# Two transformer layers: masked attention, channel mixing, cross-attention and routed experts

A Trainium2 kernel in raw Bass, and a series of changes to it. Each change is traced through the code, then its result is given.

Each engine runs its own hand-ordered block, and a job list gives each of its uses of a PSUM place (S0 to S3, T0, T1, A, M) a turn: `claim` waits for earlier jobs of that place to be emptied, `filled` and `emptied` increment its `full` and `free` counts. Layer 0 runs in 18 slots, with much of its other work placed beside the scores by `EARLY0` and `LATE0`. Cross-attention then runs in 16 units of four heads: the tensor engine computes scores by query in banks 4 and 5, `LEAD` heads ahead, for the vector engine's maxima, and scores by key in banks 0 to 3, with mask and negated maxima added, for the scalar engine's exponentials. `weigh`, `copy_out`, `turn_out` and `normalise` turn these into outputs, while `BESIDE1` lists what runs beside each (unit, head). Tokens are then scattered into per-expert bins in DRAM, and a pipeline of expert steps produces the result.

## The inputs

The reference program's inputs, by name, type and shape:

~~~text
x: float32 [4, 256, 128]
ctx_1024: float32 [4, 512, 128]
mask_BxSxS2_bf1: bool [4, 256, 512]
mask_Bx1xSxS2_ik1: int32 [4, 1, 256, 512]
L0_xattn_Wq: float32 [128, 128]
L0_xattn_Wkv: float32 [128, 256]
L0_xattn_Wo: float32 [128, 128]
L0_ffn_W_r: float32 [128, 128]
L0_ffn_W_k: float32 [128, 128]
L0_ffn_W_v: float32 [128, 128]
L0_ffn_mu_r: float32 [128]
L0_ffn_mu_k: float32 [128]
L1_xattn_wQ_w: float32 [128, 128]
L1_xattn_wQ_b: float32 [128]
L1_xattn_wK_w: float32 [128, 128]
L1_xattn_wK_b: float32 [128]
L1_xattn_wV_w: float32 [128, 128]
L1_xattn_wV_b: float32 [128]
L1_xattn_wO_w: float32 [128, 128]
L1_xattn_wO_b: float32 [128]
L1_ffn_router_w: float32 [8, 128]
L1_ffn_gate_w: float32 [8, 352, 128]
L1_ffn_up_w: float32 [8, 352, 128]
L1_ffn_down_w: float32 [8, 128, 352]
~~~

## The kernel

This version passes the check below. Parts that the changes do not touch are left out, as marked.

~~~python
import concourse.bass as bass
from concourse import mybir
from contextlib import ExitStack
F32 = mybir.dt.float32
BF16 = mybir.dt.bfloat16
I32 = mybir.dt.int32
U32 = mybir.dt.uint32
ALU = mybir.AluOpType
ACT = mybir.ActivationFunctionType
AX_X = mybir.AxisListType.X
P = 128
B, SQ, SK, D = 4, 256, 512, 128
QT, KT = SQ // P, SK // P
TILES = B * QT
TOK = B * SQ
H0, D0 = 2, 64
H1, D1 = 16, 8
SPLIT = 3
ROWS = SPLIT * SPLIT * D1
GH = 4
GROUPS = H1 // GH
UNITS = B * GROUPS
MROWS = 2 * GH
R = MROWS + ROWS
E, I = 8, 352
ITILES = [(0, 128), (128, 128), (256, 96)]
HALF = P // 2
PHASE_BATCHES = (range(B // 2), range(B // 2, B))
PHASE_TOK = tuple(SQ * len(bs) for bs in PHASE_BATCHES)
PHASE_STEPS = tuple((E + (n - E) // HALF + 1) // 2 for n in PHASE_TOK)
PHASE_AT = (0, PHASE_STEPS[0])
STEPS = sum(PHASE_STEPS)
BIN_HALVES = tuple(n // HALF for n in PHASE_TOK)
BINS_ROWS = tuple(HALF * (E * n + 2 * k - n) for n, k in zip(BIN_HALVES, PHASE_STEPS))
EXPERT = 2 * I + 3 * D
STAGES = 7
STAGES_SOONER = 3
BIG = float(2 ** 32)
EPS = 1e-5
VW = D1 + 1
ROW = 2 * D + 1
NO_TOKEN = 1 << 20
YBUFS = 8
W_SIZES = [("Wq0", 128), ("Wk0", 128), ("Wv0", 128), ("Wo0", 256), ("Wr", 128), ("Wk", 128), ("Wv", 128),
           ("wQ", 128), ("wK", 128), ("wV", 128), ("wO", 128), ("router", E), ("mu_r", 1), ("mu_k", 1),
           ("bQ", 1), ("bK", 1), ("bV", 128), ("bO", 128)]
W_FIRST = 3 * 128
C_SIZES = [("ident", 128), ("tri", 128), ("rank8", 64), ("floor8", 64), ("thresholds", E * BIN_HALVES[0]), ("upto", 64), ("bins", QT * E),
           ("ids", TILES), ("row0", PHASE_STEPS[0]), ("slot_tile", 2 * PHASE_STEPS[0] * E)]
C_FIRST = 128
# ... lines 51 to 56 left out
WCOL, WTOT = columns(W_SIZES)
CCOL, CTOT = columns(C_SIZES)
N0 = B * H0 * QT
SLOTS = N0 + 2
PLACE = {name: "A" for name in ("lnT", "q", "PV", "l2T", "rr", "vv", "l3T", "wO", "nT", "lg")}
PLACE |= {name: "M" for name in ("k0_", "wo", "kk", "fm", "oT", "pos", "Q")}
PLACE |= {name: "T" for name in ("v0_", "K", "V")}
MOVED = {}
AHEAD = 2
EARLY_AT = {"Q": 13, "parts": 13, "n0": -7, "q": -5, "k0_": -5, "PV": 5, "kk": 9, "wo": 6, "s2": 6, "n2": 7, "fm": 8, "n3": 12, "l2T": 8}
LATE_AT = {"k2": 9, "V": 4, "l3T": 12, "s0": -8, "rr": 9, "lnT": -6, "v0_": 2, "vv": 11, "s3": 11, "K": 3}
def beside0(offsets, extra):
    out = {u: list(extra.get(u, ())) for u in range(SLOTS)}
    for name, at in offsets.items():
        for b in range(AHEAD if at < 0 else 0, B):
            if 0 <= 4 * b + at < SLOTS:
                out[4 * b + at].append((name, b))
    return out
EARLY0 = beside0(EARLY_AT, {2: [("mix", 0)]})
LATE0 = beside0(LATE_AT, {5: [("c1k", 0)], 7: [("c1", 0)], 9: [("c1k", 1)], 10: [("c1", 1)], 13: [("c1k", 2), ("c1", 2)],
                          14: [("c1k", 3), ("c1", 3)]})
FIRST_Q = {15: (0, 4), 16: (4, 8), 17: (8, 12)}
LEAD = 6
BINS_FILLED_AT = {(2, 0): 0, (8, 0): 1}
BESIDE1 = {
    (0, 0): [("wo", 3)], (0, 1): [("s2", 3)], (0, 2): [("vv", 2)],
    (1, 0): [("s3", 2), ("n2", 3)], (1, 1): [("n3", 2)], (1, 2): [("l3T", 2)], (1, 3): [("l2T", 3)],
    (2, 1): [("Q", 2)], (2, 2): [("rr", 3)],
    (3, 0): [("parts", 2)], (3, 1): [("kk", 3)],
    (4, 0): [("k2", 3)], (4, 1): [("fm", 3)], (4, 2): [("vv", 3)],
# ... lines 87 to 94 left out
BESIDE2 = {(0, 0): [("oT", 3)], (0, 2): [("wO", 3), ("s4", 3)], (1, 0): [("n4", 3)], (1, 2): [("nT", 3)], (2, 0): [("lg", 3), ("hot", 3)],
           (2, 2): [("pos", 3)], (3, 0): [("tabA", 1)], (3, 2): [("tabB", 1)]}
ROWS_SOONER = PHASE_STEPS[0]
ROWS_IN_AT = {4: (8, 9), 5: (10,), 6: (11, 12), 7: (13,), 8: (14,), 9: (15,)}
def experts_parts():
    return [(s, part) for s in range(-2, STEPS + 1) for part in range(3)]
def phase_of(b):
    return b // len(PHASE_BATCHES[0])
def scores_at(u):
    return (u + 4, u + 5) if u % 2 == 0 and u + 4 < N0 else ()
def jobs_in_order():
    jobs = [("lnT0", "A"), ("k0_0", "M"), ("q0", "A")] + [(f"S{v}", f"S{v}") for v in range(4)]
    jobs += [("lnT1", "A"), ("k0_1", "M"), ("q1", "A")]
# ... lines 108 to 111 left out
            jobs.append((f"T{u}", f"T{u % 2}"))
        jobs += [(f"{n}{b}", PLACE[n].replace("T", f"T{(u + 1) % 2}")) for n, b in LATE0[u] if n in PLACE]
        jobs += [(f"QS{n}", f"S{n % 4}") for n in range(*FIRST_Q.get(u, (0, 0)))]
    jobs.append(("X0", "M"))
    for u in range(UNITS):
        for j in range(GH):
            if j == 1 and u >= 1:
                jobs.append((f"W{u - 1}", "A"))
            if j == 2 and u + 1 < UNITS:
                jobs.append((f"X{u + 1}", "M"))
            if j == 3 and u >= 1:
                jobs.append((f"O{u - 1}", "M"))
            jobs += [(f"{n}{b}", MOVED.get((n, b), PLACE[n])) for n, b in BESIDE1.get((u, j), []) if n in PLACE]
    jobs += [(f"W{UNITS - 1}", "A"), (f"O{UNITS - 1}", "M")]
    for at in experts_parts():
        jobs += [(f"{n}{b}", "M") for n, b in BESIDE2.get(at, []) if n in PLACE]
    return jobs
def placed(jobs):
    used, out = {}, {}
    for name, at in jobs:
# ... lines 132 to 134 left out
JOBS, JOBS_AT = placed(jobs_in_order())
# ... lines 136 to 143 left out
NORM = {name: k + 1 for k, name in enumerate(norms_in_order())}
SCALED_BY_POOL = {("n3", 2), ("n2", 3), ("n3", 3), ("n4", 0), ("n4", 1), ("n4", 2)}
NORM_OF = {"n0": "s0", "n2": "s2", "n3": "s3", "n4": "s4"}
def build(nc, x_d, ctxT_d, m0_d, m1_d, m1k_d, w_d, moe_d, c_d, sel_d, out_d):
    scrK = nc.dram_tensor("k_parts_dram", (B, SPLIT, P, SK), BF16, kind="Internal").ap()
    scrQ = nc.dram_tensor("q_parts_dram", (B, SPLIT, P, SQ), BF16, kind="Internal").ap()
    bins_d = [nc.dram_tensor(f"binned{ph}_dram", (n, ROW), F32, kind="Internal").ap() for ph, n in enumerate(BINS_ROWS)]
    with ExitStack() as ctx:
        def sb(name, shape, dt=F32):
            return ctx.enter_context(nc.sbuf_tensor(name, shape, dt))[:]
        def sem(name):
            return ctx.enter_context(nc.semaphore(name))
        ps = ctx.enter_context(nc.psum_tensor("banks", [P, 8, 512], F32))[:]
        PLACES = {f"S{k}": ps[:, k, :] for k in range(4)} | {f"T{k}": ps[:, 4 + k, :] for k in range(2)}
        PLACES |= {"A": ps[:, 6, :], "M": ps[:, 7, :]}
        k_raw = sb("k_region", [P, 16384])
        q_raw = sb("q_region", [P, 8192])
        p_raw = sb("p_region", [P, 8192])
        c_raw = sb("ctx_region", [P, 2048])
        m0b = sb("mask0_bias", [P, TILES * SK], BF16)
        m1b = sb("mask1_bias", [P, TILES, SK], BF16)
# ... lines 165 to 188 left out
        omu = sb("one_minus_mu", [P, 2])
        mn0 = sb("min0", [P, N0])
        den0 = sb("sum0", [P, N0])
        rd0 = sb("inv_sum0", [P, N0])
        mx1 = sb("max1", [P, 2, QT, GH])
        nm1 = sb("neg_max1_parts", [P, 2, QT, 2, GH], BF16)
        rden = sb("inv_sum1", [P, 2, QT, GH])
        def W(name):
            return w[:, WCOL[name][0]:WCOL[name][1]]
        def C(name):
            return cst[:, CCOL[name][0]:CCOL[name][1]]
        def x(t):
            return row[:, t, D:2 * D]
        def ln(t):
            return row[:, t, 0:D]
# ... lines 204 to 243 left out
        ln0_done, ln2_done, ln3_done, ln4_done = sem("ln0_done"), sem("ln2_done"), sem("ln3_done"), sem("ln4_done")
        dve_step = sem("dve_step")
        half_set, var_ready, rstd_ready = sem("half_set"), sem("var_ready"), sem("rstd_ready")
        m0_conv, m1_conv, m1k_conv = sem("m0_conv"), sem("m1_conv"), sem("m1k_conv")
        exp0 = sem("exp0")
        k_part, k_split, k_wr = sem("k_part"), sem("k_split"), sem("k_wr")
        q_split, q_wr = sem("q_split"), sem("q_wr")
        k_in = [sem(f"k_in{b}") for b in range(B)]
        q_in = [sem(f"q_in{b}") for b in range(B)]
        kact_done = sem("kact_done")
        xb_done = sem("xb_done")
        vones = sem("values_ones")
        nm_hi, rd_done = sem("neg_max1_high"), sem("inv_sum1_done")
        sq_ready, sq_used = sem("score_q_ready"), sem("score_q_used")
        negmax1 = sem("negmax1")
        st_ready, exp1 = sem("score_k_ready"), sem("exp1")
        moe_w_in, blank_set, ids_set = sem("moe_w_in"), sem("blank_set"), sem("ids_set")
        bins_blank = [sem(f"bins_blank{ph}") for ph in range(2)]
        staged = [sem(f"staged{r}") for r in range(STAGES)]
        onehot_done, slot_done, experts_done = sem("onehot_done"), sem("slot_done"), sem("experts_done")
        rows_done = sem("rows_done")
# ... lines 265 to 271 left out
        def bank(job):
            return PLACES[JOBS[job][0]]
        def half(job):
            return bank(job)[:, 0:SQ]
        def claim(eng, job):
            k, before = JOBS[job]
            if before:
                eng.wait_ge(free[k], before)
        def arrived(eng, job):
            k, before = JOBS[job]
            eng.wait_ge(full[k], before + 1)
        def filled(ins, job):
            ins.then_inc(full[JOBS[job][0]], 1)
        def emptied(ins, job):
            ins.then_inc(free[JOBS[job][0]], 1)
        def copied(eng, job):
            k, before = JOBS[job]
            eng.wait_ge(free[k], before + 1)
        def pipeline(step, first=-2, end=STEPS + 1):
            for s in range(first, end):
                step(s, s % 2, lambda n: 0 <= n < STEPS)
        @block.sync
        def _(sp):
            def rows_of(b):
                return x_d.rearrange("(t p) c -> p t c", p=P)[:, QT * b:QT * (b + 1), :]
            def context(b):
                sp.dma_start(c_raw[:, b * SK:(b + 1) * SK], ctxT_d[:, b * SK:(b + 1) * SK]).then_inc(ctx_in[b], 16)
            sp.dma_start(row[:, 0:QT, D:2 * D], rows_of(0)).then_inc(x_in[0], 16)
            sp.dma_start(ident, c_d[:, 0:C_FIRST]).then_inc(ident_in, 16)
# ... lines 301 to 311 left out
            def keys_out(b):
                sp.wait_ge(k_split, b + 1)
                sp.dma_start(scrK[b].rearrange("i p n -> p i n"), k_parts[:, b % 2, :, :]).then_inc(k_wr, 16)
            def keys_back(b):
                sp.wait_ge(k_wr, 16 * (b + 1))
                sp.dma_start(k_raw[0:MROWS, b * 4096:(b + 1) * 4096].rearrange("p (u n) -> p u n", u=GROUPS),
                             sel_d[0:MROWS, :].unsqueeze(1).broadcast_to([MROWS, GROUPS, GH * SK // 2])).then_inc(k_in[b], 16)
                sp.dma_start(kst[MROWS:R, b * H1 * SK:(b + 1) * H1 * SK],
                             scrK[b].rearrange("i (d h) n -> (i d) (h n)", h=H1).unsqueeze(1)
                             .broadcast_to([SPLIT * D1, SPLIT, H1 * SK])).then_inc(k_in[b], 16)
            def queries_out(b):
                sp.dma_start(q_raw[0:MROWS, b * 2048:(b + 1) * 2048].rearrange("p (u n) -> p u n", u=2),
                             sel_d[MROWS:2 * MROWS, :].unsqueeze(1).broadcast_to([MROWS, 2, 1024])).then_inc(q_in[b], 16)
                sp.wait_ge(q_split, b + 1)
                sp.dma_start(scrQ[b].rearrange("j p n -> p j n"), q_parts).then_inc(q_wr, 16)
                sp.wait_ge(q_wr, 16 * (b + 1))
                for i in range(SPLIT):
                    at = MROWS + i * SPLIT * D1
                    sp.dma_start(qst[at:at + SPLIT * D1, b * H1 * SQ:(b + 1) * H1 * SQ],
                                 scrQ[b].rearrange("j (d h) n -> d j (h n)", h=H1)).then_inc(q_in[b], 16)
            keys_out(0)
            keys_back(0)
            keys_out(1)
            keys_back(1)
            keys_out(2)
            arrived(sp, f"S{N0 - 1}")
            sp.wait_ge(m0_conv, TILES - QT)
            queries_out(0)
            keys_out(3)
            sp.wait_ge(m1_conv, B)
            keys_back(2)
            arrived(sp, f"PV{B - 1}")
            queries_out(1)
            sp.wait_ge(m1k_conv, B)
            keys_back(3)
            queries_out(2)
            queries_out(3)
            sp.wait_ge(st_ready, 2 * GROUPS * GH)
            sp.dma_start(moe_w[:, 0:7 * EXPERT], moe_d[:, 0:7 * EXPERT]).then_inc(moe_w_in, 16)
            sp.wait_ge(st_ready, 3 * GROUPS * GH)
            sp.dma_start(moe_w[:, 7 * EXPERT:], moe_d[:, 7 * EXPERT:]).then_inc(moe_w_in, 16)
            second = {}
            def whose(ph, steps):
                lo = PHASE_STEPS[ph] + steps[0] - PHASE_AT[ph]
                _, r = nc.values_load_multi_w_load_instructions(experts[ph][:, lo:lo + len(steps)], engines=[sp.engine], min_val=0,
                                                                max_val=E - 1,
# ... lines 358 to 368 left out
            whose(0, range(STAGES_SOONER, PHASE_STEPS[0]))
            sp.wait_ge(st_ready, UNITS * GH)
            for s in range(STAGES_SOONER, PHASE_STEPS[0]):
                weights_in(s)
# ... lines 373 to 381 left out
        def _(pool):
            g = nc.gpsimd
            def inverse_root(what, b):
                pool.wait_ge(var_ready, NORM[what, b])
                ts = slice(QT * b, QT * (b + 1))
                g.tensor_tensor(rstd[:, ts], veps[:, ts], mhalf[:, ts], ALU.pow).then_inc(rstd_ready, 1)
                kind = {"s2": "n2", "s3": "n3", "s4": "n4"}.get(what)
                if (kind, b) in SCALED_BY_POOL:
                    pool.wait_ge(rstd_ready, NORM[what, b])
                    for t in range(QT * b, QT * (b + 1)):
                        last = g.tensor_scalar(ln(t), x(t), mv[:, t, 0:1], rstd[:, t:t + 1], ALU.subtract, ALU.mult)
                    last.then_inc({"n2": ln2_done, "n3": ln3_done, "n4": ln4_done}[kind], 1)
            def mask0(t):
                c = slice(t * SK, (t + 1) * SK)
                pool.wait_ge(m0_in[t // QT], 16)
                g.tensor_scalar(m0b[:, c], m0u[:, c], 1.0, -3.4e38, ALU.subtract, ALU.mult).then_inc(m0_conv, 1)
            def split_keys(b):
                f, p = k_rest, k_parts[:, b % 2]
                copied(pool, f"K{b}")
                if b >= 2:
                    pool.wait_ge(k_wr, 16 * (b - 1))
                g.tensor_copy(p[:, 0, :], f).then_inc(k_part, 1)
                pool.wait_ge(k_part, 3 * b + 1)
                g.tensor_tensor(f, f, p[:, 0, :], ALU.subtract).then_inc(k_part, 1)
                pool.wait_ge(k_part, 3 * b + 2)
                g.tensor_copy(p[:, 1, :], f).then_inc(k_part, 1)
                pool.wait_ge(k_part, 3 * b + 3)
                g.tensor_tensor(p[:, 2, :], f, p[:, 1, :], ALU.subtract).then_inc(k_split, 1)
            def output_bias(b):
                pool.wait_ge(w_in, 16)
                pool.wait_ge(ln3_done, b + 1)
                xs = row[:, QT * b:QT * (b + 1), D:2 * D]
                g.tensor_tensor(xs, xs, W("bO").unsqueeze(1).broadcast_to([P, QT, D]), ALU.add).then_inc(xb_done, 1)
            g.memset(mhalf, -0.5).then_inc(half_set, 1)
            g.memset(ln2T[:, 0:1], 0.0).then_inc(row0_set, 1)
            g.memset(onesB, 1.0).then_inc(ones_set, 1)
            pool.wait_ge(half_set, 1)
            inverse_root("s0", 0)
            g.memset(v1[:, :, :, D1], 1.0).then_inc(vones, 1)
            pool.wait_ge(ident_in, 16)
            g.tensor_copy(identB, ident).then_inc(const_bf, 1)
            inverse_root("s0", 1)
            mask0(2)
            mask0(3)
            inverse_root("s0", 2)
            mask0(4)
            pool.wait_ge(c_in, 16)
            g.tensor_copy(triB, C("tri")).then_inc(tri_set, 1)
            g.tensor_copy(binsB, C("bins")).then_inc(tri_set, 1)
# ... lines 431 to 443 left out
            inverse_root("s3", 1)
            split_keys(3)
            output_bias(1)
            copied(pool, f"V{B - 1}")
            g.memset(blank[:, 0:2 * D], 0.0).then_inc(blank_set, 1)
            g.memset(blank[:, 2 * D:ROW].bitcast(I32), NO_TOKEN).then_inc(blank_set, 1)
            inverse_root("s2", 3)
            inverse_root("s3", 2)
            output_bias(2)
            inverse_root("s3", 3)
            output_bias(3)
            def scatter(b):
                pool.wait_ge(ln4_done, b + 1)
                pool.wait_ge(slot_done, b + 1)
                pool.wait_ge(bins_blank[phase_of(b)], 16)
                for t in range(QT * b, QT * (b + 1)):
                    g.indirect_dma_start(bins_d[phase_of(b)], bass.IndirectOffsetOnAxis(ap=slot_u[:, t:t + 1], axis=0),
                                         row[:, t, :], None).then_inc(scattered, 16)
            def rows_in(s):
                ph = 0 if s < PHASE_AT[1] else 1
                pool.wait_ge(rows_done, 2 * (ph + 1))
                pool.wait_ge(scattered, 16 * QT * (PHASE_BATCHES[ph][-1] + 1))
                g.indirect_dma_start(gin[:, s, :], None, bins_d[ph], bass.IndirectOffsetOnAxis(ap=row_at[:, s:s + 1], axis=0))\
                    .then_inc(gin_in[s], 16)
            pool.wait_ge(ids_set, 1)
            for b in PHASE_BATCHES[0]:
                inverse_root("s4", b)
                scatter(b)
            inverse_root("s4", 2)
            for s in range(ROWS_SOONER // 2):
                rows_in(s)
            scatter(2)
            for s in range(ROWS_SOONER // 2, ROWS_SOONER):
                rows_in(s)
            def step(s, par, there):
                for n in ROWS_IN_AT.get(s, ()):
                    rows_in(n)
                for kind, b in BESIDE2.get((s, 0), []) + BESIDE2.get((s, 1), []) + BESIDE2.get((s, 2), []):
                    if kind == "s4":
                        inverse_root(kind, b)
                    if kind == "pos":
                        scatter(b)
                if there(s - 1):
                    pool.wait_ge(gin_in[s - 1], 16)
                    pool.wait_ge(y_copied, s)
                    g.indirect_dma_start(out_d, bass.IndirectOffsetOnAxis(ap=gin[:, s - 1, 2 * D:ROW].bitcast(U32), axis=0),
                                         yo[:, (s - 1) % YBUFS, :], None, bounds_check=TOK - 1, oob_is_err=False)\
                        .then_inc(out_done[(s - 1) % YBUFS], 16)
            pipeline(step)
        @block.scalar
        def _(act):
            a = nc.scalar
            def masks_in(b):
                act.dma_start(m0u[:, b * QT * SK:(b + 1) * QT * SK], m0_d[:, b * QT * SK:(b + 1) * QT * SK]).then_inc(m0_in[b], 16)
            def tokens(b):
                return slice(b * SQ, (b + 1) * SQ)
            def beside(kind, b):
                job = f"{kind}{b}"
                if kind == "lnT":
                    arrived(act, job)
                    emptied(a.activation(lnT[:, tokens(b)], half(job), ACT.Copy), job)
                if kind == "q":
                    arrived(act, job)
                    emptied(a.activation(q0T[:, tokens(b)], half(job), ACT.Copy, scale=-float(D0) ** -0.5), job)
                if kind == "k0_":
                    arrived(act, job)
                    emptied(a.activation(k0T[:, b * SK:(b + 1) * SK], bank(job), ACT.Copy), job)
                if kind == "v0_":
                    arrived(act, job)
                    emptied(a.activation(v0[:, b * KT:(b + 1) * KT, :], bank(job).rearrange("p (t c) -> p t c", t=KT), ACT.Copy), job)
                if kind == "K":
                    arrived(act, job)
                    if b >= 1:
                        act.wait_ge(k_split, b)
                    emptied(a.activation(k_rest, bank(job), ACT.Identity, bias=W("bK")), job)
                if kind == "l2T":
                    arrived(act, job)
                    act.wait_ge(row0_set, 1)
                    emptied(a.activation(ln2T[:, 1:SQ + 1], half(job), ACT.Copy), job)
                if kind == "PV":
                    arrived(act, job)
                    emptied(a.activation(lnT[:, tokens(b)], half(job), ACT.Copy), job)
                if kind == "kk":
                    arrived(act, job)
                    if b >= 1:
                        arrived(act, f"vv{b - 1}")
                    emptied(a.activation(kact, half(job), ACT.Relu), job)
                if kind == "rr":
                    arrived(act, job)
                    emptied(a.activation(gate, half(job).rearrange("p (t c) -> p t c", t=QT), ACT.Tanh, scale=0.5), job)
                if kind == "l3T":
                    arrived(act, job)
                    emptied(a.activation(ln3T, half(job), ACT.Copy), job)
                if kind == "oT":
                    arrived(act, job)
                    emptied(a.activation(lnT[:, tokens(b)], half(job), ACT.Copy), job)
                if kind == "nT":
                    arrived(act, job)
                    emptied(a.activation(n3T[:, tokens(b)], half(job), ACT.Copy), job)
# ... lines 543 to 564 left out
                    weights0_by_key(u - 1)
                for kind, b in EARLY0[u] + LATE0[u]:
                    beside(kind, b)
            def minus_max_rows(u):
                arrived(act, f"X{u}")
                src = half(f"X{u}")[:, 0:P].bitcast(BF16)[0:MROWS, :]
                dst = qst[0:MROWS, u * GH * SQ:(u + 1) * GH * SQ].rearrange("p (j q) -> p j q", j=GH)
                emptied(a.activation(dst, src.unsqueeze(1).broadcast_to([MROWS, GH, SQ]), ACT.Copy), f"X{u}")
            def copy_out(u):
                arrived(act, f"W{u}")
                if u >= 2:
                    arrived(act, f"O{u - 2}")
                emptied(a.activation(osb[:, u % 2, :], half(f"W{u}"), ACT.Copy), f"W{u}")
            def exps(u, j):
                n = 4 * u + j
                act.wait_ge(st_ready, n + 1)
                if j == 0 and u >= 2:
                    arrived(act, f"W{u - 2}")
                c = 2 * (j % 2)
                a.activation(pt[:, u % 2, j, :, :].rearrange("p (c t) q -> p c (t q)", c=2), ps[:, c:c + 2, :],
                             ACT.Exp, scale=float(D1) ** -0.5).then_inc(exp1, 1)
            minus_max_rows(0)
            for u in range(UNITS):
                for j in range(GH):
                    if j == 2 and u >= 1:
                        copy_out(u - 1)
                    if (u, j) in BINS_FILLED_AT:
                        ph = BINS_FILLED_AT[u, j]
                        act.wait_ge(blank_set, 2)
                        act.dma_start(bins_d[ph].rearrange("(s p) c -> p s c", p=P),
                                      blank.unsqueeze(1).broadcast_to([P, BINS_ROWS[ph] // P, ROW])).then_inc(bins_blank[ph], 16)
                    exps(u, j)
                    if j == 2 and u + 1 < UNITS:
                        minus_max_rows(u + 1)
                    for kind, b in BESIDE1.get((u, j), []):
                        beside(kind, b)
            def step(s, par, there):
                nxt = par ^ 1
                if there(s + 1):
                    act.wait_ge(gu_ready, s + 2)
                    if s >= 1:
                        act.wait_ge(h_done, s)
                    a.activation(eg[:, nxt, :], ps[:, 4 - 2 * nxt, 0:I], ACT.Tanh, scale=0.5).then_inc(eg_done, 1)
                if there(s + 2):
                    act.wait_ge(gT_ready, s + 3)
                    if s >= 0:
                        act.wait_ge(gu_ready, s + 1)
                    a.activation(ginT[:, par, :], ps[:, 0, 0:P], ACT.Copy).then_inc(gT_copied, 1)
                for kind, b in BESIDE2.get((s, 0), []):
                    beside(kind, b)
                if there(s):
                    act.wait_ge(hT_ready, s + 1)
                    if s >= 2:
                        act.wait_ge(y_ready, s - 1)
                    for n, (c, rows) in enumerate(ITILES):
                        last = a.activation(hT[0:rows, par, n * P:(n + 1) * P], ps[0:rows, 1, n * P:(n + 1) * P], ACT.Copy,
                                            scale=0.5)
                    last.then_inc(hT_copied, 1)
                for kind, b in BESIDE2.get((s, 1), []) + BESIDE2.get((s, 2), []):
                    beside(kind, b)
# ... lines 625 to 628 left out
        def _(dve):
            v = nc.vector
            steps = [0]
            def chain(ins):
                steps[0] += 1
                ins.then_inc(dve_step, 1)
                dve.wait_ge(dve_step, steps[0])
# ... lines 636 to 739 left out
            def per_tile(c, b):
                return rt[:, c + QT * b:c + QT * (b + 1)]
            def alongside(ins):
                steps[0] += 1
                ins.then_inc(dve_step, 1)
# ... lines 745 to 828 left out
            def minus_maximum(u):
                par = u % 2
                if u >= 2:
                    arrived(dve, f"X{u - 2}")
                v.tensor_scalar(nm1[:, par, :, 0, :], mx1[:, par, :, :], -1.0, None, ALU.mult).then_inc(nm_hi, 1)
                dve.wait_ge(nm_hi, u + 1)
                v.scalar_tensor_tensor(nm1[:, par, :, 1, :], mx1[:, par, :, :], -1.0, nm1[:, par, :, 0, :],
                                       ALU.mult, ALU.subtract).then_inc(negmax1, 1)
            beside("s0", 0)
            dve.wait_ge(m0_in[0], 16)
# ... lines 839 to 854 left out
            def maxima(h):
# ... lines 856 to 858 left out
                for q in range(QT):
                    dve.wait_ge(sq_ready, 2 * (h - LEAD) + q + 1)
                    maximum(u, j, q, ps[:, 4 + q, :]).then_inc(sq_used, 1)
            def normalise(u):
                par, b, grp = u % 2, u // 4, u % 4
                arrived(dve, f"O{u}")
                src = half(f"O{u}").rearrange("p (q j c) -> p q j c", q=QT, j=GH)
                v.reciprocal(rden[:, par, :, :], src[:, :, :, D1]).then_inc(rd_done, 1)
                dve.wait_ge(rd_done, u + 1)
                dst = otok[:, QT * b:QT * (b + 1), grp * 32:(grp + 1) * 32].rearrange("p q (j d) -> p q j d", j=GH)
                emptied(v.tensor_tensor(dst, src[:, :, :, 0:D1], rden[:, par, :, :].unsqueeze(3).broadcast_to([P, QT, GH, D1]),
                                        ALU.mult), f"O{u}")
            copied(dve, f"QS{2 * LEAD - 2}")
            copied(dve, f"QS{2 * LEAD - 1}")
            for u in range(UNITS):
                for j in range(GH):
                    h = GH * u + j + LEAD
                    if h < GH * UNITS:
                        maxima(h)
                    if h % GH == GH - 1 and h < GH * UNITS:
                        dve.wait_ge(sq_used, 2 * (h - LEAD + 1))
                        minus_maximum(h // GH)
                    if j == 1 and u >= 2:
                        normalise(u - 2)
                    for kind, b in BESIDE1.get((u, j), []):
                        beside(kind, b)
            normalise(UNITS - 2)
            def step(s, par, there):
                nxt = par ^ 1
                for kind, b in BESIDE2.get((s, 0), []):
                    beside(kind, b)
                if there(s + 1):
                    dve.wait_ge(eg_done, s + 2)
                    v.scalar_tensor_tensor(eg[:, nxt, :], eg[:, nxt, :], 1.0, ps[:, 4 - 2 * nxt, 0:I], ALU.add, ALU.mult)\
                        .then_inc(silu_done, 1)
                    if s >= 1:
                        dve.wait_ge(hT_ready, s)
                    dve.wait_ge(silu_done, s + 2)
                    v.tensor_tensor(hh[:, nxt, :], ps[:, 5 - 2 * nxt, 0:I], eg[:, nxt, :], ALU.mult).then_inc(h_done, 1)
                for kind, b in BESIDE2.get((s, 1), []):
                    beside(kind, b)
                if there(s - 1):
                    dve.wait_ge(y_ready, s)
                    if s - 1 >= YBUFS:
                        dve.wait_ge(out_done[(s - 1) % YBUFS], 16 * ((s - 1) // YBUFS))
                    v.tensor_tensor(yo[:, (s - 1) % YBUFS, :], ps[:, 6, 0:P], gin[:, s - 1, D:2 * D], ALU.add).then_inc(y_copied, 1)
                for kind, b in BESIDE2.get((s, 2), []):
                    beside(kind, b)
# ... lines 907 to 910 left out
        def _(pe):
            m = nc.tensor
            def transposes(job, src, n):
                for t in range(n):
                    last = m.transpose(bank(job)[:, t * P:(t + 1) * P], src(t), ident)
                filled(last, job)
            def by_token(job, src, weight):
                for t in range(QT):
                    last = m.matmul(bank(job)[:, t * P:(t + 1) * P], src(t), W(weight), start=True, stop=True)
                filled(last, job)
            def at(b, t):
                return slice(b * SQ + t * P, b * SQ + (t + 1) * P)
            def context(b):
                pe.wait_ge(ctx_in[b], 16)
                return c_raw[:, b * SK:(b + 1) * SK]
# ... lines 926 to 930 left out
            def beside(kind, b):
# ... lines 932 to 986 left out
                if kind == "fm":
                    pe.wait_ge(m1k_conv, b + 1)
                    pe.wait_ge(ones_set, 1)
                    for t in range(KT):
# ... lines 991 to 1028 left out
            def scores0(u):
# ... lines 1030 to 1035 left out
                filled(m.matmul(bank(job), q0T[r, at(b, q)], k0T[r, b * SK:(b + 1) * SK], start=True, stop=True), job)
            def score_q(u, j, q, out):
                return m.matmul(out, qst[0:R, (u * GH + j) * SQ + q * P:(u * GH + j) * SQ + (q + 1) * P],
                                kst[0:R, (u * GH + j) * SK:(u * GH + j + 1) * SK], start=True, stop=True)
            def batch_in(b):
                pe.wait_ge(k_in[b], 32)
                pe.wait_ge(q_in[b], 64)
# ... lines 1043 to 1062 left out
                    beside(kind, b)
                for n in range(*FIRST_Q.get(u, (0, 0))):
                    if n == 0:
                        batch_in(0)
                    claim(pe, f"QS{n}")
                    filled(score_q(n // 8, n % 8 // 2, n % 2, bank(f"QS{n}")), f"QS{n}")
            def scores_q(h, q):
                u, j = h // GH, h % GH
                if h >= GH * UNITS:
                    return
                if u % 4 == 0 and j == 0 and q == 0:
                    batch_in(u // 4)
                n = 2 * (h - LEAD) + q
                if n >= 2:
                    pe.wait_ge(sq_used, n - 1)
                else:
                    copied(pe, ("K", "V")[q] + str(B - 1))
                score_q(u, j, q, ps[:, 4 + q, :]).then_inc(sq_ready, 1)
            def scores_k(u, j, c):
                b, n = u // 4, 4 * u + j
                if j == 0 and c == 0:
                    copied(pe, f"X{u}")
                if u % 4 == 0 and j == 0 and c == 0:
                    pe.wait_ge(m1k_conv, b + 1)
                if n < 2:
                    copied(pe, f"QS{2 * LEAD - 4 + 2 * n + c}")
                elif c == 0:
                    pe.wait_ge(exp1, n - 1)
                out = ps[:, 2 * (j % 2) + c, :]
                m.matmul(out, identB, m1kb[:, b * KT + 2 * c:b * KT + 2 * c + 2, :].rearrange("p t q -> p (t q)"),
                         start=True, stop=False, skip_group_check=True)
                for t in range(2):
                    k = (u * GH + j) * SK + (2 * c + t) * P
                    last = m.matmul(out[:, t * SQ:(t + 1) * SQ], kst[0:R, k:k + P],
                                    qst[0:R, (u * GH + j) * SQ:(u * GH + j + 1) * SQ], start=False, stop=True, skip_group_check=True)
                if c == 1:
                    last.then_inc(st_ready, 1)
            def weigh(u, half_of_keys):
                b = u // 4
                if half_of_keys == 0:
                    claim(pe, f"W{u}")
                    pe.wait_ge(exp1, 4 * (u + 1))
                    if u % 4 == 0:
                        copied(pe, f"V{b}")
                for t in range(2 * half_of_keys, 2 * half_of_keys + 2):
                    for j in range(GH):
                        last = m.matmul(half(f"W{u}")[32 * j:32 * j + VW, :], v1[:, b * KT + t, u % 4 * GH + j, :], pt[:, u % 2, j, t, :],
                                        start=t == 0, stop=t == KT - 1)
                if half_of_keys == 1:
                    filled(last, f"W{u}")
            def turn_max(u):
                claim(pe, f"X{u}")
                pe.wait_ge(negmax1, u + 1)
                out = half(f"X{u}")[:, 0:P].bitcast(BF16)
                for q in range(QT):
                    last = m.transpose(out[0:MROWS, q * P:(q + 1) * P], nm1[:, u % 2, q, :, :].rearrange("p a j -> p (a j)"), identB)
                filled(last, f"X{u}")
            def turn_out(u):
                claim(pe, f"O{u}")
                copied(pe, f"W{u}")
                transposes(f"O{u}", lambda q: osb[:, u % 2, q * P:(q + 1) * P], QT)
            turn_max(0)
            for u in range(UNITS):
                for j in range(GH):
                    h = GH * u + j + LEAD
                    scores_q(h, 0)
                    scores_k(u, j, 0)
                    if j == 1 and u >= 1:
                        scores_k(u, j, 1)
                        scores_q(h, 1)
                        weigh(u - 1, 0)
                        weigh(u - 1, 1)
                    else:
                        scores_q(h, 1)
                        scores_k(u, j, 1)
                    if j == 2 and u + 1 < UNITS:
                        turn_max(u + 1)
                    if j == 3 and u >= 1:
                        turn_out(u - 1)
                    for kind, b in BESIDE1.get((u, j), []):
                        beside(kind, b)
            pe.wait_ge(moe_w_in, 32)
            expert = []
            def load_expert(s):
                ph = s // PHASE_AT[1] if s < STEPS else 1
                ph = min(ph, 1)
                pe.wait_ge(experts_done, ph + 1)
                n = s - PHASE_AT[ph]
                _, r = nc.values_load_multi_w_load_instructions(experts[ph][:, n:n + 1], engines=[pe.engine], min_val=0, max_val=E - 1,
# ... lines 1152 to 1157 left out
            def step(s, par, there):
                nxt = par ^ 1
                if there(s + 1):
                    load_expert(s + 1)
                    pe.wait_ge(gT_copied, s + 2)
                    pe.wait_ge(staged[(s + 1) % STAGES], 16 * ((s + 1) // STAGES + 1))
                    if s >= 1:
                        pe.wait_ge(h_done, s)
                    for k in range(2):
                        first, second = (half_weights(s + 1, r, k * I, I) for r in range(2))
                        m.matmul(ps[0:HALF, 4 + k - 2 * nxt, 0:I], ginT[:, nxt, 0:HALF], first, start=True, stop=True)
                        last = m.matmul(ps[HALF:P, 4 + k - 2 * nxt, 0:I], ginT[:, nxt, HALF:P], second, start=True, stop=True)
                    last.then_inc(gu_ready, 1)
                if there(s + 2):
                    if s >= -1:
                        pe.wait_ge(gT_copied, s + 2)
                    pe.wait_ge(gin_in[s + 2], 16)
                    m.transpose(ps[:, 0, 0:P], gin[:, s + 2, 0:D], ident)\
                        .then_inc(gT_ready, 1)
                for kind, b in BESIDE2.get((s, 0), []):
                    beside(kind, b)
                if there(s):
                    pe.wait_ge(h_done, s + 1)
                    if s >= 1:
                        pe.wait_ge(hT_copied, s)
                    for n, (c, rows) in enumerate(ITILES):
                        last = m.transpose(ps[0:rows, 1, n * P:(n + 1) * P], hh[:, par, c:c + rows], ident)
                    last.then_inc(hT_ready, 1)
                for kind, b in BESIDE2.get((s, 1), []):
                    beside(kind, b)
                if there(s - 1):
                    pe.wait_ge(hT_copied, s)
                    if s >= 2:
                        pe.wait_ge(y_copied, s - 1)
                    for n, (_, rows) in enumerate(ITILES):
                        first, second = (half_weights(s - 1, r, 2 * I + n * D, D) for r in range(2))
                        c = n * P + HALF
                        m.matmul(ps[0:HALF, 6, 0:P], hT[0:rows, nxt, c - HALF:c], first[0:rows], start=n == 0, stop=n == 2)
                        last = m.matmul(ps[HALF:P, 6, 0:P], hT[0:rows, nxt, c:c + HALF], second[0:rows], start=n == 0, stop=n == 2)
                    last.then_inc(y_ready, 1)
                for kind, b in BESIDE2.get((s, 2), []):
                    beside(kind, b)
            pe.wait_ge(exp1, UNITS * GH - 1)
            pipeline(step, -2, 0)
            weigh(UNITS - 1, 0)
# ... lines 1203 to 1205 left out
def kernel(**inputs):
# ... lines 1207 to 1210 left out
    def by_dim(t):
        return t.reshape(t.shape[0], H1, D1).transpose(0, 2, 1).reshape(t.shape[0], D)
    def col(t):
        return t.reshape(D, 1)
# ... lines 1215 to 1230 left out
    def put(name, value):
        const[:, CCOL[name][0]:CCOL[name][1]] = np.asarray(value, np.float32).reshape(-1, CCOL[name][1] - CCOL[name][0])
# ... lines 1233 to 1235 left out
    put("rank8", np.tile(E - e, TILES))
    put("floor8", np.tile(0.5 * (e == E - 1), TILES))
    put("thresholds", np.tile(HALF * np.arange(BIN_HALVES[0]), E))
    put("upto", e[None, :] <= e[:, None])
    put("bins", np.tile(PHASE_TOK[0] // P * e, QT))
# ... lines 1241 to 1247 left out
    def rows(t):
        return np.ascontiguousarray(t.reshape(TILES, P, SK).transpose(1, 0, 2)).reshape(P, TILES * SK)
    experts = np.zeros((D, E, EXPERT), np.float32)
    experts[:, :, 0:I] = a["L1_ffn_gate_w"].transpose(2, 0, 1)
    experts[:, :, I:2 * I] = a["L1_ffn_up_w"].transpose(2, 0, 1)
    for n, (at, size) in enumerate(ITILES):
        experts[0:size, :, 2 * I + n * D:2 * I + (n + 1) * D] = a["L1_ffn_down_w"][:, :, at:at + size].transpose(2, 0, 1)
    m1 = a["mask_Bx1xSxS2_ik1"].reshape(B, SQ, SK)
    by_key = m1.transpose(0, 2, 1)
    arrays = {
        "x_dram": a["x"].reshape(TOK, D),
        "ctxT_dram": a["ctx_1024"].reshape(B * SK, D).T,
        "mask0_dram": rows(a["mask_BxSxS2_bf1"].view(np.uint8)),
        "mask1_dram": rows(m1).reshape(P, TILES, SK),
        "mask1k_dram": by_key.reshape(B * KT, P, SQ).transpose(1, 0, 2),
# ... lines 1263 to 1269 left out
    args = [nc.dram_tensor(k, t.shape, mybir.dt.from_np(t.dtype), kind="ExternalInput").ap() for k, t in arrays.items()]
    out = nc.dram_tensor("out_dram", (TOK, D), F32, kind="ExternalOutput").ap()
# ... lines 1272 to 1275 left out
~~~

## The check

Each version is built for the chip and then run in the instruction-level simulator with its race detector on. The run must end, and the outputs must be finite and agree with the reference within bounds. A version can fail by a data race (a PSUM bank conflict among them), a semaphore race, a deadlock, NaN or inf, wrong values, a read of memory that it has not written, or a refusal by the build. The simulator fills memory that was never written with NaN and refuses most reads of bytes that still belong to an earlier tile.

## Change 1, to the kernel above

This one passes the check and is taken as given; some later changes start from it.

~~~diff
--- before.py
+++ after.py
@@ -115,7 +115,7 @@
     jobs.append(("X0", "M"))
     for u in range(UNITS):
         for j in range(GH):
-            if j == 1 and u >= 1:
+            if j == 0 and u >= 1:
                 jobs.append((f"W{u - 1}", "A"))
             if j == 2 and u + 1 < UNITS:
                 jobs.append((f"X{u + 1}", "M"))
@@ -1066,37 +1066,41 @@
                         batch_in(0)
                     claim(pe, f"QS{n}")
                     filled(score_q(n // 8, n % 8 // 2, n % 2, bank(f"QS{n}")), f"QS{n}")
-            def scores_q(h, q):
+            def scores_q(h):
                 u, j = h // GH, h % GH
-                if h >= GH * UNITS:
-                    return
-                if u % 4 == 0 and j == 0 and q == 0:
+                if u % 4 == 0 and j == 0:
                     batch_in(u // 4)
-                n = 2 * (h - LEAD) + q
+                for q in range(QT):
+                    n = 2 * (h - LEAD) + q
+                    if n >= 2:
+                        pe.wait_ge(sq_used, n - 1)
+                    else:
+                        copied(pe, ("K", "V")[q] + str(B - 1))
+                    score_q(u, j, q, ps[:, 4 + q, :]).then_inc(sq_ready, 1)
+            def scores_k(u, j):
+                b, n = u // 4, 4 * u + j
+                if j == 0:
+                    copied(pe, f"X{u}")
+                if u % 4 == 0 and j == 0:
+                    pe.wait_ge(m1k_conv, b + 1)
                 if n >= 2:
-                    pe.wait_ge(sq_used, n - 1)
+                    pe.wait_ge(exp1, n - 1)
                 else:
-                    copied(pe, ("K", "V")[q] + str(B - 1))
-                score_q(u, j, q, ps[:, 4 + q, :]).then_inc(sq_ready, 1)
-            def scores_k(u, j, c):
-                b, n = u // 4, 4 * u + j
-                if j == 0 and c == 0:
-                    copied(pe, f"X{u}")
-                if u % 4 == 0 and j == 0 and c == 0:
-                    pe.wait_ge(m1k_conv, b + 1)
-                if n < 2:
-                    copied(pe, f"QS{2 * LEAD - 4 + 2 * n + c}")
-                elif c == 0:
-                    pe.wait_ge(exp1, n - 1)
-                out = ps[:, 2 * (j % 2) + c, :]
-                m.matmul(out, identB, m1kb[:, b * KT + 2 * c:b * KT + 2 * c + 2, :].rearrange("p t q -> p (t q)"),
-                         start=True, stop=False, skip_group_check=True)
-                for t in range(2):
-                    k = (u * GH + j) * SK + (2 * c + t) * P
-                    last = m.matmul(out[:, t * SQ:(t + 1) * SQ], kst[0:R, k:k + P],
-                                    qst[0:R, (u * GH + j) * SQ:(u * GH + j + 1) * SQ], start=False, stop=True, skip_group_check=True)
-                if c == 1:
-                    last.then_inc(st_ready, 1)
+                    for c in range(2):
+                        copied(pe, f"QS{2 * LEAD - 4 + 2 * n + c}")
+                first = 2 * (j % 2)
+                for c in range(2):
+                    for half in range(2):
+                        r = slice(64 * half, 64 * (half + 1))
+                        o = slice(64 * (half ^ c), 64 * ((half ^ c) + 1))
+                        m.matmul(ps[o, first + c, :], identB[r, r], m1kb[r, b * KT + 2 * c:b * KT + 2 * c + 2, :].rearrange("p t q -> p (t q)"),
+                                 start=True, stop=False, skip_group_check=True)
+                for c in range(2):
+                    for t in range(2):
+                        k = (u * GH + j) * SK + (2 * c + t) * P
+                        last = m.matmul(ps[:, first + c, t * SQ:(t + 1) * SQ], kst[0:R, k:k + P],
+                                        qst[0:R, (u * GH + j) * SQ:(u * GH + j + 1) * SQ], start=False, stop=True, skip_group_check=True)
+                last.then_inc(st_ready, 1)
             def weigh(u, half_of_keys):
                 b = u // 4
                 if half_of_keys == 0:
@@ -1124,17 +1128,13 @@
             turn_max(0)
             for u in range(UNITS):
                 for j in range(GH):
-                    h = GH * u + j + LEAD
-                    scores_q(h, 0)
-                    scores_k(u, j, 0)
+                    if GH * u + j + LEAD < GH * UNITS:
+                        scores_q(GH * u + j + LEAD)
+                    scores_k(u, j)
+                    if j == 0 and u >= 1:
+                        weigh(u - 1, 0)
                     if j == 1 and u >= 1:
-                        scores_k(u, j, 1)
-                        scores_q(h, 1)
-                        weigh(u - 1, 0)
                         weigh(u - 1, 1)
-                    else:
-                        scores_q(h, 1)
-                        scores_k(u, j, 1)
                     if j == 2 and u + 1 < UNITS:
                         turn_max(u + 1)
                     if j == 3 and u >= 1:
@@ -1253,7 +1253,8 @@
     for n, (at, size) in enumerate(ITILES):
         experts[0:size, :, 2 * I + n * D:2 * I + (n + 1) * D] = a["L1_ffn_down_w"][:, :, at:at + size].transpose(2, 0, 1)
     m1 = a["mask_Bx1xSxS2_ik1"].reshape(B, SQ, SK)
-    by_key = m1.transpose(0, 2, 1)
+    by_key = m1.transpose(0, 2, 1).reshape(B, KT, 2, P // 2, SQ).copy()
+    by_key[:, KT // 2:] = by_key[:, KT // 2:, ::-1]
     arrays = {
         "x_dram": a["x"].reshape(TOK, D),
         "ctxT_dram": a["ctx_1024"].reshape(B * SK, D).T,
~~~

## Change 2, on top of change 1

~~~diff
--- before.py
+++ after.py
@@ -75,9 +75,8 @@
 EARLY0 = beside0(EARLY_AT, {2: [("mix", 0)]})
 LATE0 = beside0(LATE_AT, {5: [("c1k", 0)], 7: [("c1", 0)], 9: [("c1k", 1)], 10: [("c1", 1)], 13: [("c1k", 2), ("c1", 2)],
                           14: [("c1k", 3), ("c1", 3)]})
-FIRST_Q = {15: (0, 4), 16: (4, 8), 17: (8, 12)}
-LEAD = 6
-BINS_FILLED_AT = {(2, 0): 0, (8, 0): 1}
+FIRST_Q = {15: (0, 4), 16: (4, 9), 17: (9, 14)}
+LEAD = 7
 BESIDE1 = {
     (0, 0): [("wo", 3)], (0, 1): [("s2", 3)], (0, 2): [("vv", 2)],
     (1, 0): [("s3", 2), ("n2", 3)], (1, 1): [("n3", 2)], (1, 2): [("l3T", 2)], (1, 3): [("l2T", 3)],
@@ -117,7 +116,7 @@
         for j in range(GH):
             if j == 0 and u >= 1:
                 jobs.append((f"W{u - 1}", "A"))
-            if j == 2 and u + 1 < UNITS:
+            if j == 1 and u + 1 < UNITS:
                 jobs.append((f"X{u + 1}", "M"))
             if j == 3 and u >= 1:
                 jobs.append((f"O{u - 1}", "M"))
@@ -192,6 +191,7 @@
         rd0 = sb("inv_sum0", [P, N0])
         mx1 = sb("max1", [P, 2, QT, GH])
         nm1 = sb("neg_max1_parts", [P, 2, QT, 2, GH], BF16)
+        nmrow = sb("neg_max1_rows", [MROWS, 2, SQ], BF16)
         rden = sb("inv_sum1", [P, 2, QT, GH])
         def W(name):
             return w[:, WCOL[name][0]:WCOL[name][1]]
@@ -255,7 +255,7 @@
         vones = sem("values_ones")
         nm_hi, rd_done = sem("neg_max1_high"), sem("inv_sum1_done")
         sq_ready, sq_used = sem("score_q_ready"), sem("score_q_used")
-        negmax1 = sem("negmax1")
+        negmax1, rows_in_q = sem("negmax1"), sem("neg_max_rows_in")
         st_ready, exp1 = sem("score_k_ready"), sem("exp1")
         moe_w_in, blank_set, ids_set = sem("moe_w_in"), sem("blank_set"), sem("ids_set")
         bins_blank = [sem(f"bins_blank{ph}") for ph in range(2)]
@@ -329,6 +329,9 @@
                     at = MROWS + i * SPLIT * D1
                     sp.dma_start(qst[at:at + SPLIT * D1, b * H1 * SQ:(b + 1) * H1 * SQ],
                                  scrQ[b].rearrange("j (d h) n -> d j (h n)", h=H1)).then_inc(q_in[b], 16)
+            def blank_bins(ph):
+                sp.dma_start(bins_d[ph].rearrange("(s p) c -> p s c", p=P),
+                             blank.unsqueeze(1).broadcast_to([P, BINS_ROWS[ph] // P, ROW])).then_inc(bins_blank[ph], 16)
             keys_out(0)
             keys_back(0)
             keys_out(1)
@@ -344,10 +347,13 @@
             queries_out(1)
             sp.wait_ge(m1k_conv, B)
             keys_back(3)
+            sp.wait_ge(blank_set, 2)
+            blank_bins(0)
             queries_out(2)
             queries_out(3)
             sp.wait_ge(st_ready, 2 * GROUPS * GH)
             sp.dma_start(moe_w[:, 0:7 * EXPERT], moe_d[:, 0:7 * EXPERT]).then_inc(moe_w_in, 16)
+            blank_bins(1)
             sp.wait_ge(st_ready, 3 * GROUPS * GH)
             sp.dma_start(moe_w[:, 7 * EXPERT:], moe_d[:, 7 * EXPERT:]).then_inc(moe_w_in, 16)
             second = {}
@@ -568,8 +574,13 @@
             def minus_max_rows(u):
                 arrived(act, f"X{u}")
                 src = half(f"X{u}")[:, 0:P].bitcast(BF16)[0:MROWS, :]
-                dst = qst[0:MROWS, u * GH * SQ:(u + 1) * GH * SQ].rearrange("p (j q) -> p j q", j=GH)
-                emptied(a.activation(dst, src.unsqueeze(1).broadcast_to([MROWS, GH, SQ]), ACT.Copy), f"X{u}")
+                if u >= 2:
+                    act.wait_ge(rows_in_q, 16 * (u - 1))
+                emptied(a.activation(nmrow[:, u % 2, :], src, ACT.Copy), f"X{u}")
+            def minus_max_to_heads(u):
+                copied(act, f"X{u}")
+                act.dma_start(qst[0:MROWS, u * GH * SQ:(u + 1) * GH * SQ].rearrange("p (j q) -> p j q", j=GH),
+                              nmrow[:, u % 2, :].unsqueeze(1).broadcast_to([MROWS, GH, SQ])).then_inc(rows_in_q, 16)
             def copy_out(u):
                 arrived(act, f"W{u}")
                 if u >= 2:
@@ -584,18 +595,15 @@
                 a.activation(pt[:, u % 2, j, :, :].rearrange("p (c t) q -> p c (t q)", c=2), ps[:, c:c + 2, :],
                              ACT.Exp, scale=float(D1) ** -0.5).then_inc(exp1, 1)
             minus_max_rows(0)
+            minus_max_to_heads(0)
             for u in range(UNITS):
                 for j in range(GH):
                     if j == 2 and u >= 1:
                         copy_out(u - 1)
-                    if (u, j) in BINS_FILLED_AT:
-                        ph = BINS_FILLED_AT[u, j]
-                        act.wait_ge(blank_set, 2)
-                        act.dma_start(bins_d[ph].rearrange("(s p) c -> p s c", p=P),
-                                      blank.unsqueeze(1).broadcast_to([P, BINS_ROWS[ph] // P, ROW])).then_inc(bins_blank[ph], 16)
                     exps(u, j)
-                    if j == 2 and u + 1 < UNITS:
+                    if j == 1 and u + 1 < UNITS:
                         minus_max_rows(u + 1)
+                        minus_max_to_heads(u + 1)
                     for kind, b in BESIDE1.get((u, j), []):
                         beside(kind, b)
             def step(s, par, there):
@@ -878,7 +886,7 @@
                     if h % GH == GH - 1 and h < GH * UNITS:
                         dve.wait_ge(sq_used, 2 * (h - LEAD + 1))
                         minus_maximum(h // GH)
-                    if j == 1 and u >= 2:
+                    if j == 0 and u >= 2:
                         normalise(u - 2)
                     for kind, b in BESIDE1.get((u, j), []):
                         beside(kind, b)
@@ -1080,14 +1088,14 @@
             def scores_k(u, j):
                 b, n = u // 4, 4 * u + j
                 if j == 0:
-                    copied(pe, f"X{u}")
+                    pe.wait_ge(rows_in_q, 16 * (u + 1))
                 if u % 4 == 0 and j == 0:
                     pe.wait_ge(m1k_conv, b + 1)
                 if n >= 2:
                     pe.wait_ge(exp1, n - 1)
                 else:
                     for c in range(2):
-                        copied(pe, f"QS{2 * LEAD - 4 + 2 * n + c}")
+                        copied(pe, f"QS{max(k for k in range(2 * LEAD) if k % 4 == 2 * n + c)}")
                 first = 2 * (j % 2)
                 for c in range(2):
                     for half in range(2):
@@ -1135,7 +1143,7 @@
                         weigh(u - 1, 0)
                     if j == 1 and u >= 1:
                         weigh(u - 1, 1)
-                    if j == 2 and u + 1 < UNITS:
+                    if j == 1 and u + 1 < UNITS:
                         turn_max(u + 1)
                     if j == 3 and u >= 1:
                         turn_out(u - 1)
~~~

The change raises LEAD to 7, sends the negated maxima through nmrow and a DMA into qst, moves X{u + 1} and normalise earlier, and blanks the bins from the sync queue. Two things are to be checked: whether rows_in_q shows each DMA landed before scores_k reads qst and nmrow is rewritten, and whether bank M's jobs are emptied in an order that lets turn_max(u + 1) run at j == 1.

`minus_max_to_heads(u)` issues its DMA after `copied(act, f"X{u}")`, so the copy into `nmrow` has completed. Each DMA adds 16 to `rows_in_q`, and `scores_k(u, 0)` waits for `16 * (u + 1)`. The DMA for u + 1 is issued after `exps(u, 1)`, which needs `scores_k(u, 1)`, issued behind that wait. So one row DMA is in flight at a time, and the count can come only from DMAs 0 to u. `nmrow` has two slots; `minus_max_rows(u)` asks for `16 * (u - 1)`, which the same chain has already passed.

With LEAD = 7, `h % GH == GH - 1` falls at j == 0, so `minus_maximum(u + 1)` runs at (u, 0), before `turn_max(u + 1)` at (u, 1). Its claim on M needs O{u - 2}, filled at (u - 1, 3) and emptied by `normalise(u - 2)` at the vector engine's (u, 0), behind maxima whose scores the tensor engine has issued. X{u + 1} is emptied by `minus_max_rows(u + 1)` at (u, 1), so M moves on. For the first heads, `max(k ...)` names QS12, QS13, QS10 and QS11, the last users of banks 0 to 3.

Verdict: it passes the check.

Result: the version passed the check.

## Change 3, to the kernel above

~~~diff
--- before.py
+++ after.py
@@ -116,13 +116,13 @@
     for u in range(UNITS):
         for j in range(GH):
             if j == 1 and u >= 1:
-                jobs.append((f"W{u - 1}", "A"))
+                jobs.append((f"W{u - 1}", "W"))
             if j == 2 and u + 1 < UNITS:
                 jobs.append((f"X{u + 1}", "M"))
             if j == 3 and u >= 1:
-                jobs.append((f"O{u - 1}", "M"))
+                jobs.append((f"O{u - 1}", "O"))
             jobs += [(f"{n}{b}", MOVED.get((n, b), PLACE[n])) for n, b in BESIDE1.get((u, j), []) if n in PLACE]
-    jobs += [(f"W{UNITS - 1}", "A"), (f"O{UNITS - 1}", "M")]
+    jobs += [(f"W{UNITS - 1}", "W"), (f"O{UNITS - 1}", "O")]
     for at in experts_parts():
         jobs += [(f"{n}{b}", "M") for n, b in BESIDE2.get(at, []) if n in PLACE]
     return jobs
@@ -155,7 +155,7 @@
             return ctx.enter_context(nc.semaphore(name))
         ps = ctx.enter_context(nc.psum_tensor("banks", [P, 8, 512], F32))[:]
         PLACES = {f"S{k}": ps[:, k, :] for k in range(4)} | {f"T{k}": ps[:, 4 + k, :] for k in range(2)}
-        PLACES |= {"A": ps[:, 6, :], "M": ps[:, 7, :]}
+        PLACES |= {"W": ps[:, 6, 0:SQ], "A": ps[:, 6, SQ:2 * SQ], "M": ps[:, 7, :], "O": ps[:, 7, SQ:2 * SQ]}
         k_raw = sb("k_region", [P, 16384])
         q_raw = sb("q_region", [P, 8192])
         p_raw = sb("p_region", [P, 8192])
~~~

The change gives the W and O jobs places and semaphores of their own, in halves of banks 6 and 7 beside A and M. Two things are to be checked: whether tensor-engine writes to one half stay ordered against other engines' accesses to the same bank, and whether no live M job reaches the columns SQ:2 * SQ that O{u} occupies.

A and W jobs now count separately. At (1, 2) the tensor engine writes l3T2 into columns 256-511 of bank 6, having waited for `exp1` 5, which is `exps(1, 0)`. `copy_out(0)`, reading W0 in the same bank, comes later in the scalar order, so nothing orders the two. The Trainium skill's PSUM page makes that a collision per bank and quadrant.

On bank 7, X, kk and oT are read through `half`, columns 0-255. `k0_` drains all of `bank(job)`, but its last slot is 4 * 3 - 5 = 7, before any O job. O's columns stay clear of these.

Every A job now lies in `ps[:, 6, SQ:2 * SQ]`, so columns 0-255 of bank 6 are first written by `weigh(0, ...)`. It writes `half(f"W{u}")[32 * j:32 * j + VW, :]`: 9 rows for each of 4 heads, 36 partitions. `copy_out(0)` reads `half(f"W{u}")` on all 128, and 92 of them have never been written. This is likely met before the collision: `copy_out(0)` needs nothing of the tensor engine past W0, filled at (1, 1), and the write of l3T2 that would collide with it comes later, at (1, 2).

Verdict: it reads memory that it has not written, or goes out of bounds.

Result: the version read memory that it had not written, or went out of bounds.

~~~text
RuntimeError: Attempt to read data for psum tensor banks (id: 1) accessed memory that's partially uninitialized
~~~

## Change 4, on top of change 2

~~~diff
--- before.py
+++ after.py
@@ -77,6 +77,7 @@
                           14: [("c1k", 3), ("c1", 3)]})
 FIRST_Q = {15: (0, 4), 16: (4, 9), 17: (9, 14)}
 LEAD = 7
+BINS_FILLED_AT = {(2, 0): 0, (8, 0): 1}
 BESIDE1 = {
     (0, 0): [("wo", 3)], (0, 1): [("s2", 3)], (0, 2): [("vv", 2)],
     (1, 0): [("s3", 2), ("n2", 3)], (1, 1): [("n3", 2)], (1, 2): [("l3T", 2)], (1, 3): [("l2T", 3)],
@@ -329,9 +330,6 @@
                     at = MROWS + i * SPLIT * D1
                     sp.dma_start(qst[at:at + SPLIT * D1, b * H1 * SQ:(b + 1) * H1 * SQ],
                                  scrQ[b].rearrange("j (d h) n -> d j (h n)", h=H1)).then_inc(q_in[b], 16)
-            def blank_bins(ph):
-                sp.dma_start(bins_d[ph].rearrange("(s p) c -> p s c", p=P),
-                             blank.unsqueeze(1).broadcast_to([P, BINS_ROWS[ph] // P, ROW])).then_inc(bins_blank[ph], 16)
             keys_out(0)
             keys_back(0)
             keys_out(1)
@@ -347,13 +345,10 @@
             queries_out(1)
             sp.wait_ge(m1k_conv, B)
             keys_back(3)
-            sp.wait_ge(blank_set, 2)
-            blank_bins(0)
             queries_out(2)
             queries_out(3)
             sp.wait_ge(st_ready, 2 * GROUPS * GH)
             sp.dma_start(moe_w[:, 0:7 * EXPERT], moe_d[:, 0:7 * EXPERT]).then_inc(moe_w_in, 16)
-            blank_bins(1)
             sp.wait_ge(st_ready, 3 * GROUPS * GH)
             sp.dma_start(moe_w[:, 7 * EXPERT:], moe_d[:, 7 * EXPERT:]).then_inc(moe_w_in, 16)
             second = {}
@@ -600,6 +595,11 @@
                 for j in range(GH):
                     if j == 2 and u >= 1:
                         copy_out(u - 1)
+                    if (u, j) in BINS_FILLED_AT:
+                        ph = BINS_FILLED_AT[u, j]
+                        act.wait_ge(blank_set, 2)
+                        act.dma_start(bins_d[ph].rearrange("(s p) c -> p s c", p=P),
+                                      blank.unsqueeze(1).broadcast_to([P, BINS_ROWS[ph] // P, ROW])).then_inc(bins_blank[ph], 16)
                     exps(u, j)
                     if j == 1 and u + 1 < UNITS:
                         minus_max_rows(u + 1)
~~~

The change moves the filling of bins_d from the sync queue back to the scalar queue, at the units listed in BINS_FILLED_AT. Two things are to be checked: whether blank_set can reach 2 without any scalar work placed after the wait at (2, 0), and whether the minus_max_to_heads DMAs sharing that queue still land before scores_k reads their rows of qst.

Pool sets `blank_set` to 2 after `inverse_root("s3", 1)`, `split_keys(3)`, `output_bias(1)` and `copied(pool, f"V{B - 1}")`. By the offset tables s3 of batch 1 is at slot 4 + 11 = 15, K of batch 3 at 12 + 3 = 15, n3 of batch 1 at 4 + 12 = 16 and V of batch 3 at 12 + 4 = 16. `split_keys(3)` also asks for `k_wr` 32, the sync queue's first two `keys_out`. All four slots are below 18, and the scalar engine finishes its slots before `minus_max_rows(0)`. The wait at (2, 0) therefore needs no later scalar work.

The bin fills increment `bins_blank[ph]`, the row DMAs `rows_in_q`, so sharing a queue mixes no counts. `scores_k(u, 0)` waits for `16 * (u + 1)`. The row DMA for u + 1 is issued only after `exps(u, 1)`, whose scores stand behind that wait, so the count belongs to DMAs 0 to u alone. The fill at (2, 0) falls between row DMAs 2 and 3: it can delay DMA 3, but `scores_k(3, 0)` still waits for 64. `scatter` waits for its own 16.

Verdict: it passes the check.

Result: the version passed the check.

## Change 5, on top of change 1

~~~diff
--- before.py
+++ after.py
@@ -878,7 +878,7 @@
                     if h % GH == GH - 1 and h < GH * UNITS:
                         dve.wait_ge(sq_used, 2 * (h - LEAD + 1))
                         minus_maximum(h // GH)
-                    if j == 1 and u >= 2:
+                    if j == 0 and u >= 2:
                         normalise(u - 2)
                     for kind, b in BESIDE1.get((u, j), []):
                         beside(kind, b)
@@ -1253,8 +1253,7 @@
     for n, (at, size) in enumerate(ITILES):
         experts[0:size, :, 2 * I + n * D:2 * I + (n + 1) * D] = a["L1_ffn_down_w"][:, :, at:at + size].transpose(2, 0, 1)
     m1 = a["mask_Bx1xSxS2_ik1"].reshape(B, SQ, SK)
-    by_key = m1.transpose(0, 2, 1).reshape(B, KT, 2, P // 2, SQ).copy()
-    by_key[:, KT // 2:] = by_key[:, KT // 2:, ::-1]
+    by_key = m1.transpose(0, 2, 1)
     arrays = {
         "x_dram": a["x"].reshape(TOK, D),
         "ctxT_dram": a["ctx_1024"].reshape(B * SK, D).T,
~~~

The change calls normalise(u - 2) at j == 0 instead of j == 1 and builds by_key as a plain transpose, without the exchange of 64-key halves. Two things are to be checked: whether O{u - 2} can be filled without vector work placed after that call, and whether the partitions o chosen in scores_k match the key order now held in m1kb.

`normalise(u - 2)` waits for O{u - 2}, which `turn_out(u - 2)` fills at the tensor engine's (u - 1, 3). Ahead of it on M stands X{u}, which needs `minus_maximum(u)`. With LEAD = 6 the test `h % GH == GH - 1` holds at j == 1, so that call is at the vector engine's (u - 1, 1). The scores issued at (u - 1, 3) wait for `sq_used` up to 8u - 2, the maxima through (u - 1, 2). All of this vector work precedes (u, 0), so the earlier call can be met.

`scores_k` sends rows `64 * half` of `m1kb` to partitions `64 * (half ^ c)`. For c = 0 they stay in place. For c = 1, key tiles 2 and 3, rows 0-63 land on 64-127 and rows 64-127 on 0-63. `by_key` is now `m1.transpose(0, 2, 1)`, so row r of each tile is key r. The score matmul reads `kst[0:R, k:k + P]` and puts key r on partition r. Key 261, partition 5 of tile 2, is therefore given the mask of key 325. Half of all keys enter `exps` with another key's mask, so forbidden keys are weighed and allowed ones dropped.

Verdict: it gives wrong values.

Result: the version gave wrong values.

~~~text
output 0 (4, 256, 128): relative error 1.526e-01 (under 2e-2 is asked for); farthest at (3, 82, 116): -7.331697940826416 for 19.46725845336914
~~~
